# A change to a kernel

A Trainium2 kernel in raw Bass. Each change is traced through the code before it is run; then its result is given, and at the end why.

## The inputs

From the reference program:

~~~python
kernel_name = 'mk_xattn_ffn_d1_seqx_r8_5ba744'
~~~

The reference program's inputs, by name, type and shape:

~~~text
x: float32 [16, 256, 128]
ctx_768: float32 [16, 1601, 96]
L0_xattn_Wq: float32 [128, 1024]
L0_xattn_Wk: float32 [96, 1024]
L0_xattn_Wv: float32 [96, 1024]
L0_xattn_Wo: float32 [1024, 128]
L0_xattn_bo: float32 [128]
L0_ffn_router_weight: float32 [32, 128]
L0_ffn_router_bias: float32 [32]
L0_ffn_gate_w: float32 [32, 64, 128]
L0_ffn_up_w: float32 [32, 64, 128]
L0_ffn_down_w: float32 [32, 128, 64]
L0_ffn_shared_gate_w: float32 [128, 128]
L0_ffn_shared_up_w: float32 [128, 128]
L0_ffn_shared_down_w: float32 [128, 128]
~~~

## The kernel

This version passes the check below. Parts that the changes do not touch are left out, as marked.

~~~python
from contextlib import ExitStack
import concourse.bass as bass
from concourse import mybir
ALU = mybir.AluOpType
ACT = mybir.ActivationFunctionType
AX = mybir.AxisListType
F32 = mybir.dt.float32
F32R = mybir.dt.float32r
I32 = mybir.dt.int32
P = 128
BANK = 512
TOP_K, N_EGROUP, TOPK_EGROUP, ROUTE_SCALE = 4, 4, 2, 2.5
EPS = 1e-5
BIG = 1e30
def xattn_moe(nc, x, ctx, Wq, Wk, Wv, Wo, bo, router_w, router_b, gate_w, up_w, down_w,
              sh_gate_w, sh_up_w, sh_down_w, out):
    B, NQ, D = x.shape
    _, NC, DC = ctx.shape
    INNER = Wq.shape[1]
    DH = 64
    H = INNER // DH
    E, EI, _ = gate_w.shape
    SCALE = float(DH) ** -0.5
    assert D == P and NQ == 2 * P and H == 16 and EI * 2 == P and sh_gate_w.shape[0] == P
    GH = 4
    GQ = GH * NQ
    NGB = H // GH
    NG = B * NGB
    FULL = NC // P
    TAIL = NC - FULL * P
    S = FULL + 1
    QT = 4
    SPAD = NGB * QT
    MAXW = 402
    DOUBLES = 4 * MAXW - NC
    NM = 4 * (GQ // P)
    T = B * NQ // P
    NCH = T // 4
    NP = E // 2 + 1
    YW = D + 1
    OW = DC + 1
    stack = ExitStack()
    with stack:
        def sb(where, name, shape, dt=F32):
            return where.enter_context(nc.sbuf_tensor(name, shape, dt))
        def sem(name):
            return stack.enter_context(nc.semaphore(name))
# ... lines 48 to 59 left out
        xnT = sb(att, "xnT", [P, (B + 1) * NQ])
# ... lines 61 to 65 left out
        cT_hi = sb(att, "cT_hi", [OW, 2, SPAD * P], F32R)
        cT_lo = sb(att, "cT_lo", [DC, 2, SPAD * P], F32R)
        v_hi = sb(att, "v_hi", [P, 2, SPAD, OW], F32R)
        v_lo = sb(att, "v_lo", [P, 2, SPAD, OW], F32R)
        qT_hi = sb(att, "qT_hi", [OW, 2, GQ], F32R)
        qT_lo = sb(att, "qT_lo", [DC, 2, GQ], F32R)
        qT_max = sb(att, "qT_max", [DC, GQ], F32R)
# ... lines 73 to 75 left out
        oT = sb(att, "oT", [OW, GQ])
        with ExitStack() as early:
# ... lines 78 to 81 left out
            WT = sb(early, "WT", [P, 3, P])
        p_full = sb(att, "p_full", [P, 2, GQ])
        p_hi = sb(att, "p_hi", [P, 4, GQ], F32R)
        p_lo = sb(att, "p_lo", [P, 4, GQ], F32R)
# ... lines 86 to 117 left out
        st = stack.enter_context(nc.psum_tensor("st", [P, 2, 2, BANK], F32))
        op = stack.enter_context(nc.psum_tensor("op", [P, 2, BANK], F32))
        side = stack.enter_context(nc.psum_tensor("side", [P, 2, BANK], F32))
# ... lines 121 to 124 left out
        s_set = sem("buffers_preset")
# ... lines 126 to 135 left out
        s_abk = sem("weight_products_kept")
        s_As = sem("A_staged")
        s_cs = sem("context_staged")
        s_fill = sem("side_job_made")
        s_drain = sem("side_job_used")
        s_ch = sem("context_hi_kept")
        s_v = sem("values_split")
        s_qh = sem("queries_hi_kept")
        s_mc = sem("maxima_combined")
        s_ml = sem("maxima_row_landed")
        s_qk = sem("scores_made")
        s_ex = sem("probabilities_made")
        s_lo = sem("probabilities_lo_kept")
        s_pv = sem("output_accumulated")
        s_oe = sem("output_kept")
# ... lines 151 to 172 left out
        x_tok = x.rearrange("b (q p) d -> p (b q) d", p=P)
        out_tok = out.rearrange("b (q p) d -> p (b q) d", p=P)
        both = lambda t: t.rearrange("p a b -> p (a b)")
        J_Q, J_C, J_M = 0, 2, 3
        J_Y = [J_M + NM, J_M + NM + 1, J_M + NM + 3, J_M + NM + 4]
        J_T = J_M + NM + 2
        JOBS = J_T + 3
        J0_Q, J0_M, J0_T = NGB, NGB + 2, NGB + 2 + NM
        JOBS0 = J0_T + 1
        assert JOBS % 2 == 0
        def bank0(j):
            return side[:, j % 2, :]
        def bank(j):
            return side[:, (JOBS0 + j) % 2, :]
        a_ps, b_ps = (side[:, 1, :], op[:, 1, :]), (op[:, 0, :], st[:, 0, 1, :])
        def rows(s):
            return P if s < FULL else TAIL
        def groups(eng, body, before=None):
            with eng.Fori(0, B // 2) as bb:
                for par in range(2):
                    if before:
                        before(eng.snap(bb * 2 + par), bb, par)
                    with eng.Fori(0, NGB) as i:
                        body(eng.snap(bb * (2 * NGB) + (par * NGB) + i), bb * 2 + par, i, par)
        wturns = []
        hi_kept, lo_kept = 0, 1
        for lo in range(0, 3 * NP, 4):
            hi = min(lo + 4, 3 * NP)
# ... lines 201 to 204 left out
        def after_attention(eng):
            eng.wait_ge(s_drain, JOBS0 + JOBS * NG + GH)
            eng.wait_ge(s_v, NG + NGB)
            eng.wait_ge(s_As, NG + 1)
            eng.wait_ge(s_ml, 16 * NG + 16)
            for par in range(2):
                eng.wait_ge(s_nat[par], 48 * (B // 2 + 1))
        block = stack.enter_context(nc.Block())
        @block.sync
        def _(sp):
            sp.dma_start(x1[:, 2:T + 2, :], x_tok).then_inc(s_x, 16)
            def load_context(batch, par):
                src = ctx[batch, 0:FULL * P, :].rearrange("(p t) d -> p t d", t=FULL)
                sp.dma_start(nat[:, par, 0:FULL, :], src).then_inc(s_nat[par], 16)
                sp.dma_start(nat[0:TAIL, par, FULL, :], ctx[batch, FULL * P:NC, :]).then_inc(s_nat[par], 16)
                sp.dma_start(nat[TAIL:TAIL + DOUBLES, par, FULL, :],
                             ctx[batch, 0:DOUBLES, :]).then_inc(s_nat[par], 16)
            sp.wait_ge(s_set, 1)
            load_context(0, 0)
            sp.dma_start(Wq_sb[:, :], Wq).then_inc(s_w, 16)
            sp.dma_start(Wk_sb[:, :], Wk).then_inc(s_w, 16)
            sp.dma_start(Wv_sb[:, :], Wv).then_inc(s_w, 16)
            sp.dma_start(Wo_sb[:, :, :], Wo.rearrange("(c p) n -> p c n", p=P)).then_inc(s_w, 16)
            sp.dma_start(bo_rows[:, :], bo.rearrange("(a d) -> a d", a=1).to_broadcast([P, D])).then_inc(s_w, 16)
            load_context(1, 1)
            def send_max_row(used, slot):
                sp.wait_ge(s_drain, used)
                sp.dma_start(qT_hi[DC:OW, slot, :].bitcast(F32).rearrange("o (a b) -> o a b", b=P),
                             m_row[:, :].bitcast(F32)).then_inc(s_ml, 16)
            send_max_row(JOBS0, 0)
            def before(b, bb, par):
                sp.wait_ge(s_v, b * NGB + NGB)
                sp.wait_ge(s_cs, b * NGB + NGB)
                load_context((bb * 2 + (par + 2)) % B, par)
            def body(G, b, i, par):
                send_max_row(G * JOBS + (JOBS0 + J_T + 1), (i + 1) % 2)
            groups(sp, body, before)
            after_attention(sp)
            for k, (w, shared) in enumerate(((gate_w, sh_gate_w), (up_w, sh_up_w))):
                for two in range(2):
                    src = w.rearrange("(c t) i h -> t i c h", t=2)[two]
                    sp.dma_start(w_nat[two * EI:(two + 1) * EI, k, 0:NP - 1, :], src).then_inc(s_mw, 16)
                sp.dma_start(w_nat[:, k, NP - 1, :], shared).then_inc(s_mw, 16)
            sp.dma_start(w_nat[:, 2, 0:NP - 1, :].rearrange("p c (t i) -> p (c t) i", t=2),
                         down_w.rearrange("e h i -> h e i")).then_inc(s_mw, 16)
            sp.dma_start(w_nat[:, 2, NP - 1, :], sh_down_w).then_inc(s_mw, 16)
            sp.dma_start(rw_nat[:, :], router_w).then_inc(s_mw, 16)
            sp.dma_start(rb_rows[:, :], router_b.rearrange("(a e) -> a e", a=1).to_broadcast([P, E])).then_inc(s_mw, 16)
            with sp.Fori(0, NCH) as c:
                sp.wait_ge(s_fin, c + 2)
                sp.dma_start(out_tok[:, bass.ds(c * 4, 4), :], x1[:, bass.ds(c * 4 + 2, 4), :]).then_inc(s_out, 16)
            sp.wait_ge(s_out, 16 * NCH)
        @block.gpsimd
        def _(pool):
            steps = [0]
            def link(ins):
                steps[0] += 1
                ins.then_inc(s_plink, 1)
                pool.wait_ge(s_plink, steps[0])
            link(pool.memset(ident[:, :], 0.0))
            pool.affine_select(out=ident[:, :], in_=ident[:, :], compare_op=ALU.not_equal, fill=1.0,
                               base=0, pattern=[[-1, P]], channel_multiplier=1).then_inc(s_id, 1)
            pool.wait_ge(s_id, 1)
            def stage_A(g):
                pool.tensor_copy(A_stage[:, :, :], A_all[:, bass.ds(g * GH, GH), :]).then_inc(s_As, 1)
            def stage_context(i, par):
                pool.tensor_copy(c_stage[:, :, :], nat[:, par, bass.ds(i * QT, QT), :]).then_inc(s_cs, 1)
            def split_values(count, i, par):
                tiles = bass.ds(i * QT, QT)
                pool.tensor_copy(v_hi[:, par, tiles, 0:DC], nat[:, par, tiles, :]).then_inc(s_vh, 1)
                pool.wait_ge(s_vh, count + 1)
                pool.tensor_tensor(v_lo[:, par, tiles, 0:DC], nat[:, par, tiles, :],
                                   v_hi[:, par, tiles, 0:DC].bitcast(F32), ALU.subtract).then_inc(s_v, 1)
            pool.wait_ge(s_nat[0], 48)
            for i in range(NGB):
                if i:
                    pool.wait_ge(s_fill, i)
                stage_context(i, 0)
                split_values(i, i, 0)
            pool.wait_ge(s_abk, H // 2)
            stage_A(0)
            pool.wait_ge(s_fill, J0_Q + 2)
            def body(G, b, i, par):
                pool.wait_ge(s_fill, G * JOBS + (JOBS0 - JOBS + J_C + 1))
                stage_A((i + 1) % NGB)
                pool.wait_ge(s_nat[1 - par], (b // 2) * 48 + 48 * (par + 1))
                stage_context(i, 1 - par)
                pool.wait_ge(s_oe, G + 1)
                split_values(G + NGB, i, 1 - par)
            groups(pool, body)
            after_attention(pool)
            link(pool.memset(sel_plain[:, :, :], 0.0))
            pick = sel_plain[:, :, :].rearrange("p c (t i) -> p c t i", t=2)
            for base in (0, -E):
                link(pool.affine_select(out=pick, in_=pick, compare_op=ALU.not_equal, fill=1.0, base=base,
                                        pattern=[[-2, E // 2], [-1, 2], [0, EI]], channel_multiplier=1))
            pool.tensor_copy(sel[:, :, :], sel_plain[:, :, :]).then_inc(s_mp, 1)
            link(pool.iota(turn_i[:, :], pattern=[[-1, E]], base=E, channel_multiplier=0))
            pool.tensor_copy(turn[:, :], turn_i[:, :]).then_inc(s_mp, 1)
            pool.memset(w_cat[:, :, 2 * E:P], 0.0).then_inc(s_mp, 1)
        @block.tensor
        def _(pe):
            pe.sem_inc(s_xt, 1)
            pe.sem_inc(s_lg, 1)
            pe.wait_ge(s_id, 1)
            def turn_tokens(count):
                for u in range(2):
                    k = count + u
                    pe.wait_ge(s_xn, k + 1)
                    if u == 0:
                        pe.wait_ge(s_xT, count + 1)
                    for t in range(4):
                        mm = pe.transpose(st[:, u, 0, t * P:(t + 1) * P], xn[:, u, t, :], ident[:, :])
                    mm.then_inc(s_xt, 1)
            with pe.Fori(0, NCH // 2) as k:
                turn_tokens(k * 2)
            pe.wait_ge(s_w, 80)
            for c in range(H // 2):
# ... lines 323 to 330 left out
                for j in range(2):
                    r = slice(j * DH, (j + 1) * DH)
                    pe.matmul(a_ps[j][:, 0:DC], WT[r, 0, :], WT[r, 1, 0:DC], start=True, stop=True)
                    mm = pe.matmul(b_ps[j][0:DC, 0:P], WT[r, 2, 0:DC], Wo_sb[r, c, :], start=True, stop=True)
                mm.then_inc(s_ab, 1)
            pe.wait_ge(s_abk, H // 2)
            def turn_context(where, count):
                pe.wait_ge(s_cs, count)
                for t in range(QT):
                    mm = pe.transpose(where[0:DC, t * P:(t + 1) * P], c_stage[:, t, :], ident[:, :])
                mm.then_inc(s_fill, 1)
            def project_queries(where, k, batch):
                for h in range(2):
                    mm = pe.matmul(where[0:DC, h * NQ:(h + 1) * NQ], A_stage[:, 2 * k + h, :],
                                   xnT[:, bass.ds(batch * NQ, NQ)], start=True, stop=True)
                mm.then_inc(s_fill, 1)
            def max_scores(where, k, par):
                pe.matmul(where[:, 0:MAXW], qT_max[:, (k // 4) * P:(k // 4 + 1) * P],
                          cT_hi[0:DC, par, (k % 4) * MAXW:(k % 4 + 1) * MAXW],
                          start=True, stop=True).then_inc(s_fill, 1)
            def turn_maxima(where, g):
                pe.wait_ge(s_mc, g + 1)
                pe.transpose(where[0:NM // 4, 0:P], m_neg[:, :], ident[:, :]).then_inc(s_fill, 1)
            def bank_free0(j):
                pe.wait_ge(s_drain, j - 1)
            for i in range(NGB):
                if i >= 2:
                    bank_free0(i)
                turn_context(bank0(i), i + 1)
            pe.wait_ge(s_set, 11)
            pe.wait_ge(s_xT, NCH + 1)
            pe.wait_ge(s_As, 1)
            for k in range(2):
                bank_free0(J0_Q + k)
                project_queries(bank0(J0_Q + k), k, 0)
            pe.wait_ge(s_qh, 4)
            for k in range(NM):
                bank_free0(J0_M + k)
                max_scores(bank0(J0_M + k), k, 0)
            bank_free0(J0_T)
            turn_maxima(bank0(J0_T), 0)
            def scores(G, s, i, par):
                m = rows(s)
                keys = slice(s * P, s * P + m)
                for j in range(2):
                    cols = slice(j * BANK, (j + 1) * BANK)
                    o = st[0:m, s % 2, j, :]
                    pe.matmul(o, cT_hi[:, par, keys], qT_hi[:, i % 2, cols], start=True, stop=False)
                    pe.matmul(o, cT_hi[0:DC, par, keys], qT_lo[:, i % 2, cols], start=False, stop=False)
                    mm = pe.matmul(o, cT_lo[:, par, keys], qT_hi[0:DC, i % 2, cols], start=False, stop=True)
                mm.then_inc(s_qk, 1)
            def weigh(s, par):
                m = rows(s)
                for j in range(2):
                    cols = slice(j * BANK, (j + 1) * BANK)
                    o = op[0:OW, j, :]
                    pe.matmul(o, v_hi[0:m, par, s, :], p_hi[0:m, s % 4, cols], start=(s == 0), stop=False)
                    pe.matmul(o, v_hi[0:m, par, s, :], p_lo[0:m, s % 4, cols], start=False, stop=False)
                    mm = pe.matmul(o, v_lo[0:m, par, s, :], p_hi[0:m, s % 4, cols], start=False,
                                   stop=(s == S - 1))
                mm.then_inc(s_pv, 1)
            def project_head(where, h, g):
                for q in range(2):
                    at = h * NQ + q * P
                    mm = pe.matmul(where[:, q * YW:(q + 1) * YW], oT[:, at:at + P],
                                   B_all[:, g * GH + h, :], start=True, stop=True)
                mm.then_inc(s_fill, 1)
            def body(G, b, i, par):
                n = pe.snap(G * S)
                jobs = pe.snap(G * JOBS + JOBS0)
                def bank_free(j):
                    pe.wait_ge(s_drain, jobs + (j - 1))
                def qk(s):
                    if s == 0:
                        pe.wait_ge(s_ml, G * 16 + 16)
                    elif s >= 2:
                        pe.wait_ge(s_ex, n + (s - 1))
                    scores(G, s, i, par)
                def pv(s):
                    if s == 0:
                        pe.wait_ge(s_v, b * NGB + NGB)
                        pe.wait_ge(s_oe, G + 1)
                    pe.wait_ge(s_lo, n + (s + 1))
                    weigh(s, par)
                def queries(k):
                    bank_free(J_Q + k)
                    if k == 0:
                        pe.wait_ge(s_As, G + 2)
                    project_queries(bank(J_Q + k), k, b + (i + 1) // NGB)
                next_par = (par + (i + 1) // NGB) % 2
                made = [0]
                def maxima(count):
                    if made[0] == 0:
                        pe.wait_ge(s_qh, G * 4 + 8)
                    for _ in range(count):
                        k = made[0]
                        bank_free(J_M + k)
                        max_scores(bank(J_M + k), k, next_par)
                        made[0] += 1
                def head(h):
                    bank_free(J_Y[h])
                    project_head(bank(J_Y[h]), h, (i + (NGB - 1)) % NGB)
                qk(0)
                qk(1)
                queries(0)
                qk(2)
                queries(1)
                pv(0)
                qk(3)
                bank_free(J_C)
                turn_context(bank(J_C), G + (NGB + 1))
                pv(1)
                maxima(2)
                for s in range(4, 11):
                    qk(s)
                    maxima(2)
                    pv(s - 2)
                    maxima(2)
                qk(11)
                maxima(2)
                pv(9)
                head(0)
                qk(12)
                head(1)
                pv(10)
                bank_free(J_T)
                turn_maxima(bank(J_T), G + 1)
                pv(11)
                head(2)
                head(3)
                pv(12)
            groups(pe, body)
            pe.wait_ge(s_oe, NG + 1)
            for h in range(GH):
                pe.wait_ge(s_drain, JOBS0 + JOBS * NG + h - 1)
                project_head(bank(h), h, NGB - 1)
            after_attention(pe)
# ... lines 468 to 495 left out
            with pe.Fori(0, NCH) as c:
                n = pe.snap(c * NP)
                chunk = bass.ds(c * BANK, BANK)
                def three(o, k, p):
                    pe.matmul(o, gu_hi[:, k, p, :], x2T_hi[:, chunk], start=True, stop=False)
                    pe.matmul(o, gu_hi[:, k, p, :], x2T_lo[:, chunk], start=False, stop=False)
                    return pe.matmul(o, gu_lo[:, k, p, :], x2T_hi[:, chunk], start=False, stop=True)
                def down(p):
                    pe.wait_ge(s_hd, n + (p + 1))
                    if p == 0:
                        pe.wait_ge(s_fin, c + 1)
                    for t in range(4):
                        mm = pe.matmul(op[:, 0, t * P:(t + 1) * P], hid[:, p % 3, t * P:(t + 1) * P],
                                       dT[:, p, :], start=(p == 0 and t == 0), stop=(p == NP - 1),
                                       skip_group_check=True)
                    mm.then_inc(s_dn, 1)
                for p in range(NP):
# ... lines 513 to 518 left out
                    if p < NP - 1:
                        mm = pe.matmul(rep_ps[:, p % 2, :], sel[:, p, :], wT[:, chunk], start=True, stop=True)
                    mm.then_inc(s_up, 1)
                    if p >= 1:
                        down(p - 1)
                down(NP - 1)
        @block.scalar
        def _(act):
            act.sem_inc(s_xT, 1)
            act.sem_inc(s_oe, 1)
            act.sem_inc(s_ls, 1)
            act.wait_ge(s_var, 1)
            act.activation(std[:, :], var[:, :], ACT.Sqrt).then_inc(s_std, 1)
            with act.Fori(0, NCH // 2) as k:
                for u in range(2):
                    act.wait_ge(s_xt, k * 2 + (u + 2))
                    act.activation(xnT[:, bass.ds(k * (2 * BANK) + u * BANK, BANK)], st[:, u, 0, :],
                                   ACT.Copy).then_inc(s_xT, 1)
            def context_hi(where, i, par):
                act.activation(cT_hi[0:DC, par, bass.ds(i * BANK, BANK)], where[0:DC, :],
                               ACT.Copy).then_inc(s_ch, 1)
            def queries_hi(where, k, slot):
                cols = slice(k * BANK, (k + 1) * BANK)
                act.activation(qT_max[:, cols], where[0:DC, :], ACT.Copy).then_inc(s_qh, 1)
                act.activation(qT_hi[0:DC, slot, cols], where[0:DC, :], ACT.Copy).then_inc(s_qh, 1)
            act.wait_ge(s_set, 11)
            for i in range(NGB):
                act.wait_ge(s_fill, i + 1)
                context_hi(bank0(i), i, 0)
            for k in range(2):
                act.wait_ge(s_fill, J0_Q + k + 1)
                queries_hi(bank0(J0_Q + k), k, 0)
            act.preload_act_table(ACT.Exp)
            def body(G, b, i, par):
                n = act.snap(G * S)
                jobs = act.snap(G * JOBS + JOBS0)
                def exp(s):
                    m = rows(s)
                    act.wait_ge(s_qk, n + (s + 1))
                    if s >= 2:
                        act.wait_ge(s_lo, n + (s - 1))
                    act.activation(p_full[0:m, s % 2, :], both(st[0:m, s % 2]), ACT.Exp, scale=SCALE)
                    if s >= 4:
                        act.wait_ge(s_pv, n + (s - 3))
                    act.activation(p_hi[0:m, s % 4, :], both(st[0:m, s % 2]), ACT.Exp,
                                   scale=SCALE).then_inc(s_ex, 1)
                def queries(k):
                    act.wait_ge(s_fill, jobs + (J_Q + k + 1))
                    queries_hi(bank(J_Q + k), k, (i + 1) % 2)
                exp(0)
                exp(1)
                queries(0)
                exp(2)
                queries(1)
                exp(3)
                act.wait_ge(s_fill, jobs + (J_C + 1))
                context_hi(bank(J_C), i, 1 - par)
                for s in range(4, S):
                    exp(s)
                act.wait_ge(s_pv, n + S)
                act.activation(oT[:, :], both(op[0:OW]), ACT.Copy).then_inc(s_oe, 1)
            groups(act, body)
            after_attention(act)
            act.wait_ge(s_var, 2)
            act.activation(std[:, :], var[:, :], ACT.Sqrt).then_inc(s_std, 1)
            for j, (lo, cut, hi, _, _) in enumerate(wturns):
# ... lines 585 to 587 left out
                if cut > lo:
                    act.activation(gu[:, lo:cut, :], src[:, 0:cut - lo, :], ACT.Copy).then_inc(s_kh, 1)
                if hi > cut:
                    act.activation(dT[:, cut - 2 * NP:hi - 2 * NP, :], src[:, cut - lo:hi - lo, :],
                                   ACT.Copy).then_inc(s_kh, 1)
            with act.Fori(0, NCH // 2) as k:
                for u in range(2):
# ... lines 595 to 599 left out
                for u in range(2):
                    act.wait_ge(s_lg, k * 2 + (u + 2))
                    act.activation(score[:, bass.ds(k * 8 + u * 4, 4), :],
                                   side[:, 0, 0:4 * E].rearrange("p (a b) -> p a b", b=E),
                                   ACT.Exp, scale=-1.0).then_inc(s_ls, 1)
            for c in range(NCH):
                act.wait_ge(s_wf, c + 1)
                act.activation(wT[:, c * BANK:(c + 1) * BANK], side[:, 1, :], ACT.Copy).then_inc(s_wk, 1)
            with act.Fori(0, NCH) as c:
                n = act.snap(c * NP)
                for p in range(NP):
                    act.wait_ge(s_ga, n + (p + 1))
                    if p >= 2:
                        act.wait_ge(s_hd, n + (p - 1))
                    act.activation(act_g[:, p % 2, :], st[:, 0, p % 2, :], ACT.Silu).then_inc(s_si, 1)
        @block.vector
        def _(dve):
            dve.sem_inc(s_fin, 1)
            steps = [0]
            def link(ins):
                steps[0] += 1
                ins.then_inc(s_link, 1)
                dve.wait_ge(s_link, steps[0])
            def layernorm_stats(base, count):
                with dve.Fori(0, T) as t:
                    dve.bn_stats(stats[:, t, :], x1[:, t + 2, :]).then_inc(s_st, 1)
                dve.wait_ge(s_st, T * count)
                me, m2e, mo, m2o = (stats[:, :, j] for j in (1, 2, 4, 5))
                link(dve.tensor_tensor(mean[:, :], me, mo, ALU.add))
# ... lines 629 to 633 left out
                dve.scalar_tensor_tensor(var[:, :], dif[:, :], 0.25, var[:, :], ALU.mult,
                                         ALU.add).then_inc(s_var, 1)
                dve.wait_ge(s_std, count)
                link(dve.reciprocal(rstd[:, :], std[:, :]))
            def normalise(k, u, base):
                dve.wait_ge(s_xt, k * 2 + (base + 1))
                for t in range(4):
                    tile = k * 8 + (u * 4 + t)
                    ins = dve.tensor_scalar(xn[:, u, t, :], x1[:, tile + 2, :], mean[:, bass.ds(tile, 1)],
                                            rstd[:, bass.ds(tile, 1)], ALU.subtract, ALU.mult)
                ins.then_inc(s_xn, 1)
            for k, (ap, value) in enumerate((
                    (nat[:, :, :, :], 0.0), (B_all[DC:OW, :, :], 0.0), (cT_hi[DC:OW, :, :].bitcast(F32), 1.0),
                    (v_hi[:, :, :, DC:OW].bitcast(F32), 1.0), (v_lo[:, :, :, DC:OW].bitcast(F32), 0.0),
                    (xnT[:, B * NQ:(B + 1) * NQ], 0.0), (oT[0:DC, :], 0.0), (oT[DC:OW, :], 1.0),
                    (x1[:, 0:2, :], 0.0), (B_all[0:DC, :, D:YW], 0.0))):
                dve.memset(ap, value).then_inc(s_set, 1)
            dve.wait_ge(s_set, 2)
            dve.memset(B_all[DC:OW, :, D:YW], 1.0).then_inc(s_set, 1)
            dve.wait_ge(s_x, 16)
            layernorm_stats(0, 1)
# ... lines 655 to 661 left out
            for c in range(H // 2):
                dve.wait_ge(s_wt, c + 1)
                dve.tensor_copy(WT[:, 0, :], side[:, 0, 0:P])
                dve.tensor_copy(WT[:, 1, 0:DC], side[:, 0, P:P + DC])
                dve.tensor_copy(WT[:, 2, 0:DC], side[:, 0, 2 * P:2 * P + DC]).then_inc(s_wT, 1)
                if c == 0:
                    dve.wait_ge(s_set, 11)
                dve.wait_ge(s_ab, c + 1)
                for j in range(2):
                    dve.tensor_copy(A_all[:, 2 * c + j, :], a_ps[j][:, 0:DC])
                    ins = dve.tensor_copy(B_all[0:DC, 2 * c + j, 0:D], b_ps[j][0:DC, 0:P])
                ins.then_inc(s_abk, 1)
            def context_lo(where, count, i, par):
                dve.wait_ge(s_ch, count)
                cols = bass.ds(i * BANK, BANK)
                dve.tensor_tensor(cT_lo[:, par, cols], where[0:DC, :],
                                  cT_hi[0:DC, par, cols].bitcast(F32), ALU.subtract).then_inc(s_drain, 1)
            def queries_lo(where, count, k, slot):
                dve.wait_ge(s_qh, count)
                cols = slice(k * BANK, (k + 1) * BANK)
                dve.tensor_tensor(qT_lo[:, slot, cols], where[0:DC, :],
                                  qT_max[:, cols].bitcast(F32), ALU.subtract).then_inc(s_drain, 1)
            def reduce_max(where, filled, k):
                dve.wait_ge(s_fill, filled)
                dve.tensor_reduce(m_part[:, k:k + 1], where[:, 0:MAXW], AX.X, ALU.max).then_inc(s_drain, 1)
            def combine_max(reduced):
                dve.wait_ge(s_drain, reduced)
                dve.tensor_reduce(m_neg[:, :], m_part[:, :].rearrange("p (a b) -> p a b", b=4), AX.X,
                                  ALU.max, negate=True).then_inc(s_mc, 1)
            def keep_max_rows(where, filled):
                dve.wait_ge(s_fill, filled)
                dve.tensor_copy(m_row[:, :], where[0:NM // 4, 0:P]).then_inc(s_drain, 1)
            def add_head(where, filled, count, batch1):
                dve.wait_ge(s_fill, filled)
                ys = where[:, 0:2 * YW].rearrange("p (q y) -> p q y", q=2)
                dve.reciprocal(recip[:, :].rearrange("p (q y) -> p q y", q=2), ys[:, :, D:YW]).then_inc(s_rc, 1)
                dve.wait_ge(s_rc, count)
                for q in range(2):
                    tile = batch1 * 2 + q
                    ins = dve.scalar_tensor_tensor(x1[:, tile, :], ys[:, q, 0:D], recip[:, q:q + 1],
                                                   x1[:, tile, :], ALU.mult, ALU.add)
                ins.then_inc(s_drain, 1)
            for i in range(NGB):
                context_lo(bank0(i), i + 1, i, 0)
# ... lines 706 to 708 left out
                reduce_max(bank0(J0_M + k), J0_M + k + 1, k)
            combine_max(J0_M + NM)
            keep_max_rows(bank0(J0_T), J0_T + 1)
            def body(G, b, i, par):
                n = dve.snap(G * S)
                jobs = dve.snap(G * JOBS + JOBS0)
                batch1 = b + (i + (NGB - 1)) // NGB
                def lo(s):
                    m = rows(s)
                    dve.wait_ge(s_ex, n + (s + 1))
                    dve.tensor_tensor(p_lo[0:m, s % 4, :], p_full[0:m, s % 2, :],
                                      p_hi[0:m, s % 4, :].bitcast(F32), ALU.subtract).then_inc(s_lo, 1)
                made = [0]
                def maxima(count):
                    for _ in range(count):
                        k = made[0]
                        reduce_max(bank(J_M + k), jobs + (J_M + k + 1), k)
                        made[0] += 1
                def head(h):
                    dve.wait_ge(s_drain, jobs + J_Y[h])
                    add_head(bank(J_Y[h]), jobs + (J_Y[h] + 1), G * GH + (h + 1), batch1)
                lo(0)
                lo(1)
                queries_lo(bank(J_Q), G * 4 + 6, 0, (i + 1) % 2)
                lo(2)
                queries_lo(bank(J_Q + 1), G * 4 + 8, 1, (i + 1) % 2)
                context_lo(bank(J_C), G + (NGB + 1), i, 1 - par)
                maxima(2)
                for s in range(4, 11):
                    lo(s - 1)
                    maxima(4)
                lo(10)
                maxima(2)
                combine_max(jobs + (J_M + NM))
                head(0)
                head(1)
                lo(11)
                dve.wait_ge(s_ml, G * 16 + 16)
                keep_max_rows(bank(J_T), jobs + (J_T + 1))
                lo(12)
                head(2)
                head(3)
            groups(dve, body)
            for h in range(GH):
                dve.wait_ge(s_drain, JOBS0 + JOBS * NG + h)
                add_head(bank(h), JOBS0 + JOBS * NG + h + 1, NG * GH + h + 1, B)
            after_attention(dve)
# ... lines 756 to 781 left out
            EG = E // N_EGROUP
# ... lines 783 to 848 left out
_INS = ['x', 'ctx_768', 'L0_xattn_Wq', 'L0_xattn_Wk', 'L0_xattn_Wv', 'L0_xattn_Wo', 'L0_xattn_bo',
        'L0_ffn_router_weight', 'L0_ffn_router_bias', 'L0_ffn_gate_w', 'L0_ffn_up_w', 'L0_ffn_down_w',
        'L0_ffn_shared_gate_w', 'L0_ffn_shared_up_w', 'L0_ffn_shared_down_w']
def kernel(**inputs):
# ... lines 853 to 857 left out
    for name in _INS:
        a = np.ascontiguousarray(inputs[name])
        arrays[f"in_{name}"] = a
        args.append(nc.dram_tensor(f"in_{name}", a.shape, mybir.dt.from_np(a.dtype), kind="ExternalInput").ap())
    out = nc.dram_tensor("out_x", inputs["x"].shape, F32, kind="ExternalOutput").ap()
# ... lines 863 to 866 left out
~~~

## The check

Each version is built for the chip and then run in the instruction-level simulator with its race detector on. The run must end, and the outputs must be finite and agree with the reference within bounds. A version can fail by a data race, a semaphore race, a deadlock, NaN or inf, wrong values, a read of memory that it has not written, or a refusal by the build. The simulator fills memory that was never written with NaN and refuses most reads of bytes that still belong to an earlier tile.

## Change 1, to the kernel above

~~~diff
--- before.py
+++ after.py
@@ -173,12 +173,16 @@
         x_tok = x.rearrange("b (q p) d -> p (b q) d", p=P)
         out_tok = out.rearrange("b (q p) d -> p (b q) d", p=P)
         both = lambda t: t.rearrange("p a b -> p (a b)")
-        J_Q, J_C, J_M = 0, 2, 3
-        J_Y = [J_M + NM, J_M + NM + 1, J_M + NM + 3, J_M + NM + 4]
-        J_T = J_M + NM + 2
-        JOBS = J_T + 3
-        J0_Q, J0_M, J0_T = NGB, NGB + 2, NGB + 2 + NM
-        JOBS0 = J0_T + 1
+        SLOTS = {2: ("MM", "MM"), 3: ("MM", "MM"), 4: ("MC", "MM"), 5: ("MM", "MM"), 6: ("MM", "MM"),
+                 7: ("MM", "MY"), 8: ("MM", "MY"), 9: ("MM", "MY"), 10: ("MM", "MMY"), 11: ("", "T"),
+                 12: ("", "QQ")}
+        order = "".join(a + b for a, b in SLOTS.values())
+        job_at = {kind: [j for j, o in enumerate(order) if o == kind] for kind in "MCYTQ"}
+        assert len(job_at["M"]) == NM
+        J_Q, J_C, J_M, J_T, J_Y = job_at["Q"], job_at["C"][0], job_at["M"], job_at["T"][0], job_at["Y"]
+        JOBS = len(order)
+        J0_Q, J0_M, J0_T, J0_Q1 = NGB, NGB + 2, NGB + 2 + NM, NGB + 3 + NM
+        JOBS0 = J0_Q1 + 2
         assert JOBS % 2 == 0
         def bank0(j):
             return side[:, j % 2, :]
@@ -187,13 +191,17 @@
         a_ps, b_ps = (side[:, 1, :], op[:, 1, :]), (op[:, 0, :], st[:, 0, 1, :])
         def rows(s):
             return P if s < FULL else TAIL
-        def groups(eng, body, before=None):
+        def slot(s):
+            return s % 3 if s < S - 1 else 3
+        def groups(eng, body, before=None, peel=0):
             with eng.Fori(0, B // 2) as bb:
                 for par in range(2):
                     if before:
                         before(eng.snap(bb * 2 + par), bb, par)
-                    with eng.Fori(0, NGB) as i:
+                    with eng.Fori(0, NGB - peel) as i:
                         body(eng.snap(bb * (2 * NGB) + (par * NGB) + i), bb * 2 + par, i, par)
+                    for i in range(NGB - peel, NGB):
+                        body(eng.snap(bb * (2 * NGB) + (par * NGB + i)), bb * 2 + par, i, par)
         wturns = []
         hi_kept, lo_kept = 0, 1
         for lo in range(0, 3 * NP, 4):
@@ -205,7 +213,7 @@
         def after_attention(eng):
             eng.wait_ge(s_drain, JOBS0 + JOBS * NG + GH)
             eng.wait_ge(s_v, NG + NGB)
-            eng.wait_ge(s_As, NG + 1)
+            eng.wait_ge(s_As, NG + 2)
             eng.wait_ge(s_ml, 16 * NG + 16)
             for par in range(2):
                 eng.wait_ge(s_nat[par], 48 * (B // 2 + 1))
@@ -231,7 +239,7 @@
                 sp.wait_ge(s_drain, used)
                 sp.dma_start(qT_hi[DC:OW, slot, :].bitcast(F32).rearrange("o (a b) -> o a b", b=P),
                              m_row[:, :].bitcast(F32)).then_inc(s_ml, 16)
-            send_max_row(JOBS0, 0)
+            send_max_row(J0_T + 1, 0)
             def before(b, bb, par):
                 sp.wait_ge(s_v, b * NGB + NGB)
                 sp.wait_ge(s_cs, b * NGB + NGB)
@@ -284,11 +292,12 @@
             pool.wait_ge(s_abk, H // 2)
             stage_A(0)
             pool.wait_ge(s_fill, J0_Q + 2)
+            stage_A(1)
             def body(G, b, i, par):
-                pool.wait_ge(s_fill, G * JOBS + (JOBS0 - JOBS + J_C + 1))
-                stage_A((i + 1) % NGB)
+                pool.wait_ge(s_fill, G * JOBS + JOBS0)
                 pool.wait_ge(s_nat[1 - par], (b // 2) * 48 + 48 * (par + 1))
                 stage_context(i, 1 - par)
+                stage_A((i + 2) % NGB)
                 pool.wait_ge(s_oe, G + 1)
                 split_values(G + NGB, i, 1 - par)
             groups(pool, body)
@@ -306,6 +315,7 @@
         def _(pe):
             pe.sem_inc(s_xt, 1)
             pe.sem_inc(s_lg, 1)
+            pe.sem_inc(s_pv, 1)
             pe.wait_ge(s_id, 1)
             def turn_tokens(count):
                 for u in range(2):
@@ -345,8 +355,9 @@
                                    xnT[:, bass.ds(batch * NQ, NQ)], start=True, stop=True)
                 mm.then_inc(s_fill, 1)
             def max_scores(where, k, par):
-                pe.matmul(where[:, 0:MAXW], qT_max[:, (k // 4) * P:(k // 4 + 1) * P],
-                          cT_hi[0:DC, par, (k % 4) * MAXW:(k % 4 + 1) * MAXW],
+                tile, part = k % (NM // 4), k // (NM // 4)
+                pe.matmul(where[:, 0:MAXW], qT_max[:, tile * P:(tile + 1) * P],
+                          cT_hi[0:DC, par, part * MAXW:(part + 1) * MAXW],
                           start=True, stop=True).then_inc(s_fill, 1)
             def turn_maxima(where, g):
                 pe.wait_ge(s_mc, g + 1)
@@ -369,7 +380,11 @@
                 max_scores(bank0(J0_M + k), k, 0)
             bank_free0(J0_T)
             turn_maxima(bank0(J0_T), 0)
-            def scores(G, s, i, par):
+            pe.wait_ge(s_As, 2)
+            for k in range(2):
+                bank_free0(J0_Q1 + k)
+                project_queries(bank0(J0_Q1 + k), k, 0)
+            def scores(s, i, par):
                 m = rows(s)
                 keys = slice(s * P, s * P + m)
                 for j in range(2):
@@ -384,9 +399,9 @@
                 for j in range(2):
                     cols = slice(j * BANK, (j + 1) * BANK)
                     o = op[0:OW, j, :]
-                    pe.matmul(o, v_hi[0:m, par, s, :], p_hi[0:m, s % 4, cols], start=(s == 0), stop=False)
-                    pe.matmul(o, v_hi[0:m, par, s, :], p_lo[0:m, s % 4, cols], start=False, stop=False)
-                    mm = pe.matmul(o, v_lo[0:m, par, s, :], p_hi[0:m, s % 4, cols], start=False,
+                    pe.matmul(o, v_hi[0:m, par, s, :], p_hi[0:m, slot(s), cols], start=(s == 0), stop=False)
+                    pe.matmul(o, v_hi[0:m, par, s, :], p_lo[0:m, slot(s), cols], start=False, stop=False)
+                    mm = pe.matmul(o, v_lo[0:m, par, s, :], p_hi[0:m, slot(s), cols], start=False,
                                    stop=(s == S - 1))
                 mm.then_inc(s_pv, 1)
             def project_head(where, h, g):
@@ -401,65 +416,51 @@
                 def bank_free(j):
                     pe.wait_ge(s_drain, jobs + (j - 1))
                 def qk(s):
-                    if s == 0:
-                        pe.wait_ge(s_ml, G * 16 + 16)
-                    elif s >= 2:
-                        pe.wait_ge(s_ex, n + (s - 1))
-                    scores(G, s, i, par)
+                    pe.wait_ge(s_ex, n + (s - 1))
+                    scores(s, i, par)
                 def pv(s):
                     if s == 0:
                         pe.wait_ge(s_v, b * NGB + NGB)
                         pe.wait_ge(s_oe, G + 1)
-                    pe.wait_ge(s_lo, n + (s + 1))
+                    pe.wait_ge(s_lo, n + (s + 2))
                     weigh(s, par)
-                def queries(k):
-                    bank_free(J_Q + k)
-                    if k == 0:
-                        pe.wait_ge(s_As, G + 2)
-                    project_queries(bank(J_Q + k), k, b + (i + 1) // NGB)
                 next_par = (par + (i + 1) // NGB) % 2
-                made = [0]
-                def maxima(count):
-                    if made[0] == 0:
-                        pe.wait_ge(s_qh, G * 4 + 8)
-                    for _ in range(count):
-                        k = made[0]
-                        bank_free(J_M + k)
-                        max_scores(bank(J_M + k), k, next_par)
-                        made[0] += 1
-                def head(h):
-                    bank_free(J_Y[h])
-                    project_head(bank(J_Y[h]), h, (i + (NGB - 1)) % NGB)
-                qk(0)
-                qk(1)
-                queries(0)
-                qk(2)
-                queries(1)
-                pv(0)
-                qk(3)
-                bank_free(J_C)
-                turn_context(bank(J_C), G + (NGB + 1))
-                pv(1)
-                maxima(2)
-                for s in range(4, 11):
-                    qk(s)
-                    maxima(2)
-                    pv(s - 2)
-                    maxima(2)
-                qk(11)
-                maxima(2)
-                pv(9)
-                head(0)
-                qk(12)
-                head(1)
-                pv(10)
-                bank_free(J_T)
-                turn_maxima(bank(J_T), G + 1)
-                pv(11)
-                head(2)
-                head(3)
-                pv(12)
-            groups(pe, body)
+                made = dict.fromkeys("MCYTQ", 0)
+                def side_jobs(kinds):
+                    for kind in kinds:
+                        k = made[kind]
+                        j = job_at[kind][k]
+                        made[kind] += 1
+                        pe.wait_ge(s_drain, jobs + (j - 1))
+                        if kind == "M":
+                            if k == 0:
+                                pe.wait_ge(s_qh, G * 4 + 8)
+                            max_scores(bank(j), k, next_par)
+                        elif kind == "C":
+                            turn_context(bank(j), G + (NGB + 1))
+                        elif kind == "Y":
+                            project_head(bank(j), k, (i + (NGB - 1)) % NGB)
+                        elif kind == "T":
+                            turn_maxima(bank(j), G + 1)
+                        else:
+                            if k == 0:
+                                pe.wait_ge(s_As, G + 3)
+                            project_queries(bank(j), k, b + (i + 2) // NGB)
+                for t in range(2, S):
+                    qk(t)
+                    side_jobs(SLOTS[t][0])
+                    pv(t - 2)
+                    side_jobs(SLOTS[t][1])
+                pv(S - 2)
+                pe.wait_ge(s_ml, G * 16 + 32)
+                pe.wait_ge(s_ex, n + S)
+                scores(0, (i + 1) % 2, next_par)
+                pv(S - 1)
+                scores(1, (i + 1) % 2, next_par)
+            pe.wait_ge(s_ml, 16)
+            scores(0, 0, 0)
+            scores(1, 0, 0)
+            groups(pe, body, peel=1)
             pe.wait_ge(s_oe, NG + 1)
             for h in range(GH):
                 pe.wait_ge(s_drain, JOBS0 + JOBS * NG + h - 1)
@@ -525,7 +526,6 @@
         @block.scalar
         def _(act):
             act.sem_inc(s_xT, 1)
-            act.sem_inc(s_oe, 1)
             act.sem_inc(s_ls, 1)
             act.wait_ge(s_var, 1)
             act.activation(std[:, :], var[:, :], ACT.Sqrt).then_inc(s_std, 1)
@@ -548,36 +548,39 @@
             for k in range(2):
                 act.wait_ge(s_fill, J0_Q + k + 1)
                 queries_hi(bank0(J0_Q + k), k, 0)
+            for k in range(2):
+                act.wait_ge(s_fill, J0_Q1 + k + 1)
+                queries_hi(bank0(J0_Q1 + k), k, 1)
+            act.wait_ge(s_set, 12)
             act.preload_act_table(ACT.Exp)
+            def keep_output(steps):
+                act.wait_ge(s_pv, steps + 1)
+                act.activation(oT[:, :], both(op[0:OW]), ACT.Copy).then_inc(s_oe, 1)
             def body(G, b, i, par):
                 n = act.snap(G * S)
                 jobs = act.snap(G * JOBS + JOBS0)
                 def exp(s):
                     m = rows(s)
                     act.wait_ge(s_qk, n + (s + 1))
-                    if s >= 2:
-                        act.wait_ge(s_lo, n + (s - 1))
+                    if s != 1:
+                        act.wait_ge(s_lo, n + (max(s - 2, -1) + 2))
                     act.activation(p_full[0:m, s % 2, :], both(st[0:m, s % 2]), ACT.Exp, scale=SCALE)
-                    if s >= 4:
-                        act.wait_ge(s_pv, n + (s - 3))
-                    act.activation(p_hi[0:m, s % 4, :], both(st[0:m, s % 2]), ACT.Exp,
+                    if 3 <= s < S - 1:
+                        act.wait_ge(s_pv, n + (s - 1))
+                    act.activation(p_hi[0:m, slot(s), :], both(st[0:m, s % 2]), ACT.Exp,
                                    scale=SCALE).then_inc(s_ex, 1)
-                def queries(k):
-                    act.wait_ge(s_fill, jobs + (J_Q + k + 1))
-                    queries_hi(bank(J_Q + k), k, (i + 1) % 2)
                 exp(0)
-                exp(1)
-                queries(0)
-                exp(2)
-                queries(1)
-                exp(3)
-                act.wait_ge(s_fill, jobs + (J_C + 1))
-                context_hi(bank(J_C), i, 1 - par)
-                for s in range(4, S):
+                keep_output(n)
+                for s in range(1, S):
                     exp(s)
-                act.wait_ge(s_pv, n + S)
-                act.activation(oT[:, :], both(op[0:OW]), ACT.Copy).then_inc(s_oe, 1)
+                    if "C" in SLOTS.get(s + 1, ("",))[0]:
+                        act.wait_ge(s_fill, jobs + (J_C + 1))
+                        context_hi(bank(J_C), i, 1 - par)
+                for k in range(2):
+                    act.wait_ge(s_fill, jobs + (J_Q[k] + 1))
+                    queries_hi(bank(J_Q[k]), k, i % 2)
             groups(act, body)
+            keep_output(NG * S)
             after_attention(act)
             act.wait_ge(s_var, 2)
             act.activation(std[:, :], var[:, :], ACT.Sqrt).then_inc(s_std, 1)
@@ -614,6 +617,7 @@
                     act.activation(act_g[:, p % 2, :], st[:, 0, p % 2, :], ACT.Silu).then_inc(s_si, 1)
         @block.vector
         def _(dve):
+            dve.sem_inc(s_lo, 1)
             dve.sem_inc(s_fin, 1)
             steps = [0]
             def link(ins):
@@ -671,6 +675,7 @@
                     dve.tensor_copy(A_all[:, 2 * c + j, :], a_ps[j][:, 0:DC])
                     ins = dve.tensor_copy(B_all[0:DC, 2 * c + j, 0:D], b_ps[j][0:DC, 0:P])
                 ins.then_inc(s_abk, 1)
+            dve.memset(op[0:OW, :, :], 0.0).then_inc(s_set, 1)
             def context_lo(where, count, i, par):
                 dve.wait_ge(s_ch, count)
                 cols = bass.ds(i * BANK, BANK)
@@ -683,6 +688,7 @@
                                   qT_max[:, cols].bitcast(F32), ALU.subtract).then_inc(s_drain, 1)
             def reduce_max(where, filled, k):
                 dve.wait_ge(s_fill, filled)
+                k = k % (NM // 4) * 4 + k // (NM // 4)
                 dve.tensor_reduce(m_part[:, k:k + 1], where[:, 0:MAXW], AX.X, ALU.max).then_inc(s_drain, 1)
             def combine_max(reduced):
                 dve.wait_ge(s_drain, reduced)
@@ -709,6 +715,8 @@
                 reduce_max(bank0(J0_M + k), J0_M + k + 1, k)
             combine_max(J0_M + NM)
             keep_max_rows(bank0(J0_T), J0_T + 1)
+            for k in range(2):
+                queries_lo(bank0(J0_Q1 + k), 2 * k + 6, k, 1)
             def body(G, b, i, par):
                 n = dve.snap(G * S)
                 jobs = dve.snap(G * JOBS + JOBS0)
@@ -716,38 +724,35 @@
                 def lo(s):
                     m = rows(s)
                     dve.wait_ge(s_ex, n + (s + 1))
-                    dve.tensor_tensor(p_lo[0:m, s % 4, :], p_full[0:m, s % 2, :],
-                                      p_hi[0:m, s % 4, :].bitcast(F32), ALU.subtract).then_inc(s_lo, 1)
-                made = [0]
-                def maxima(count):
-                    for _ in range(count):
-                        k = made[0]
-                        reduce_max(bank(J_M + k), jobs + (J_M + k + 1), k)
-                        made[0] += 1
-                def head(h):
-                    dve.wait_ge(s_drain, jobs + J_Y[h])
-                    add_head(bank(J_Y[h]), jobs + (J_Y[h] + 1), G * GH + (h + 1), batch1)
+                    dve.tensor_tensor(p_lo[0:m, slot(s), :], p_full[0:m, s % 2, :],
+                                      p_hi[0:m, slot(s), :].bitcast(F32), ALU.subtract).then_inc(s_lo, 1)
+                made = dict.fromkeys("MCYTQ", 0)
+                def side_jobs(kinds):
+                    for kind in kinds:
+                        k = made[kind]
+                        j = job_at[kind][k]
+                        made[kind] += 1
+                        filled = jobs + (j + 1)
+                        if kind == "M":
+                            reduce_max(bank(j), filled, k)
+                            if k == NM - 1:
+                                combine_max(filled)
+                        elif kind == "C":
+                            context_lo(bank(j), G + (NGB + 1), i, 1 - par)
+                        elif kind == "Y":
+                            dve.wait_ge(s_drain, jobs + j)
+                            add_head(bank(j), filled, G * GH + (k + 1), batch1)
+                        elif kind == "T":
+                            dve.wait_ge(s_ml, G * 16 + 16)
+                            keep_max_rows(bank(j), filled)
+                        else:
+                            queries_lo(bank(j), G * 4 + (10 + 2 * k), k, i % 2)
                 lo(0)
-                lo(1)
-                queries_lo(bank(J_Q), G * 4 + 6, 0, (i + 1) % 2)
-                lo(2)
-                queries_lo(bank(J_Q + 1), G * 4 + 8, 1, (i + 1) % 2)
-                context_lo(bank(J_C), G + (NGB + 1), i, 1 - par)
-                maxima(2)
-                for s in range(4, 11):
-                    lo(s - 1)
-                    maxima(4)
-                lo(10)
-                maxima(2)
-                combine_max(jobs + (J_M + NM))
-                head(0)
-                head(1)
-                lo(11)
-                dve.wait_ge(s_ml, G * 16 + 16)
-                keep_max_rows(bank(J_T), jobs + (J_T + 1))
-                lo(12)
-                head(2)
-                head(3)
+                for t in range(2, S):
+                    lo(t - 1)
+                    if t == S - 1:
+                        lo(t)
+                    side_jobs(SLOTS[t][0] + SLOTS[t][1])
             groups(dve, body)
             for h in range(GH):
                 dve.wait_ge(s_drain, JOBS0 + JOBS * NG + h)
~~~

### Trace

1. The diff, in order.
- `SLOTS`/`order`/`job_at` replace the job constants. `J0_Q1` and `JOBS0` are renumbered, which touches s_fill, s_drain and the two `side` banks.
- `slot(s)` re-indexes p_hi/p_lo. `groups` gains `peel`. The s_As total is NG+2.
- sync: the first max row waits for `J0_T + 1`.
- pool: `stage_A` runs two groups ahead, with a new fill wait.
- tensor: `sem_inc(s_pv, 1)`, max jobs ordered by part, queries for group 1 up front, `scores(0)` and `scores(1)` of the next group at the end of the body, peel=1.
- scalar: initial s_oe increment removed; `keep_output` moved after exp(0) of the next group; s_lo/s_pv waits shifted; wait s_set 12.
- vector: `sem_inc(s_lo, 1)`, memset of `op[0:OW]` to 0.0, m_part remap, side jobs, `queries_lo` for group 1.

2. Job counts. M per slot 2..10: 4,4,3,4,4,3,3,3,4 = 32 = NM. With C, four Y, T and two Q this is 40 = JOBS, as before. C is j=9, T 37, Q 38 and 39. J0_T=38, J0_Q1=39, JOBS0=41. Bank parity is (41+j)%2, continuing bank0(40)=0 with bank 1. The counts agree.

3. Is p_hi overwritten while PE reads it? s_pv starts at 1. exp(3) waits n+2, so pv(0) is done; exp(11) waits n+10, so pv(8) is done. exp(12) uses slot 3, whose reader pv(12) of the last group is behind keep_output's n+1. exp(0) writes slot 0, last read by pv(9). It waits for s_qk of scores(0), issued after pv(11), and the skill's TensorE page says matmuls complete in program order. For p_full, s_lo starts at 1: exp(s) waits n+s, so lo(s-2) is done, and exp(0) waits n+1. Closed.

4. Are st and qT safe for the early scores? `pe.wait_ge(s_ex, n + S)` covers exp(11) and exp(12), the readers of st[1] and st[0]. s_ml G*16+32 is the row for group G+1, sent after T drains. Body G writes queries of G+2 into slot i%2 after exp(12), hence after scores(12) of G. s_qh is 8 before body 0; body G adds to 4G+10 and 4G+12, the two counts `queries_lo` waits for. qT_max is rewritten only after Q's s_fill, behind every M job. Closed.

5. Context and maxima. With i=3, chunk 3 (columns 1536..2047) arrives at j=9. Part 3 (1206..1607) is first read at k=24, far beyond j=11, where the bank wait implies C has drained. The m_part column k%8*4 + k//8 equals tile*4+part. combine_max waits for its own last reduce at s_drain = filled. The T job waits s_mc G+2, from one initial combine plus G+1. Closed.

6. Does the schedule hang? At t, PE's first side jobs need drains from t-1, after lo(t-2). Its second jobs need DVE past lo(t-1), which needs scores(t-1), lo(t-3) and pv(t-4), all issued. At t=12, lo(12) needs exp(12), which needs only qk(12) and lo(10). T drains at t=11, so SP sends the row before `scores(0)`. PE's C at t=4 needs s_cs G+5; pool stages after s_fill G*40+41, all earlier jobs. stage_A makes G+3, as Q waits. exp(3) needs pv(1), which is issued before C. No cycle.

7. Peel and last trip. Python i=3 gives next_par=(par+1)%2, slot 0, head group 2, query batch b+1 at most B, the zeroed xnT columns. The unused last scores are finite. Closed.

8. s_oe. The initial increment is gone, but keep_output in body G makes s_oe G+1 once group G-1's output is kept, and the last call makes NG+1. v and op reuse waits still mean the same. So in body 0 keep_output runs with s_pv=1 from `sem_inc`, before any pv, and it writes all of oT from op.

9. What is in op then? `dve.memset(op[0:OW, :, :], 0.0)` follows DVE's last reads of the weight products, whose PE writes s_ab orders. fp32 writes by VectorE to PSUM are legal, and ScalarE waits s_set 12. So neither a race nor an unwritten read. The value, however, is 0 on every row, including row DC, which is the softmax denominator.

10. Question: does that zero reach a divisor? The old start kept `oT[0:DC]`=0 and `(oT[DC:OW, :, ], 1.0)`, a dummy output with denominator 1. Now `act.activation(oT[:, :], both(op[0:OW]), ACT.Copy)` replaces the 1 by 0 before PE's body 0 Y jobs, since pv(0) waits s_oe 1 and the first Y is in slot 7. Column D of `project_head` is the sum over 65 rows of oT times B_all[:, h, D]. B_all[0:DC, :, D] is 0 and B_all[DC, :, D] is 1, so ys[:, :, D] = oT[DC] = 0.

11. Following it: `dve.reciprocal(recip..., ys[:, :, D:YW])` takes 1/0 = inf in all four Y jobs. Then `scalar_tensor_tensor` forms 0 * inf + x1, which is NaN. At G=0, batch1 = 0 + (0+3)//4 = 0, so tiles 0 and 1 of x1 receive it. These are the padding tiles; layernorm reads t+2 and the output reads from tile 2 on. At G=1 batch1 is 1 and oT holds a real group with a positive denominator. The NaN stays out of `out`, but inf and NaN are produced on the way on every schedule. No printed line skips Y in body 0 or restores row DC to 1.

12. Weighing. The waits, slots, banks and job numbers close. The one certain fault is the zero denominator in the first body's dummy heads: inf in recip, then NaN in x1's padding. The remaining doubt is whether a non-finite value confined to padding is counted; the check names finite outputs, while a simulator watching instruction results stops at the reciprocal. The forecast is a non-finite value on the way.

Verdict before the run: it produces NaN or inf (chance of passing: 14 in 100).

### Result

The version failed with a data race.

~~~text
RaceCondition: Single-core race (core 0)
WRITE(op) without proper synchronization with prior op READ(op) which is DVE instruction #138, but this WRITE is only synchronized with DVE instructions through #136.
Prior Instruction I-3786 : DVE TensorCopy out=[dt.float32@B_all_set+1806:[[2064, 96], [1, 128]]] in=[dt.float32@op_set:[[1024, 96], [1, 128]]] 
Current Instruction I-3789 : DVE Memset out=[dt.float32@op_set:[[1024, 97], [1, 1024]]] mode=Const constant=0  update:S[buffers_preset]++1
~~~

## Trying a fix

The detector refuses memset I-3789, which writes `op`, because copy I-3786 (DVE #138) may still be reading it. Offset 1806 is 14 rows of 129, so the copy is `B_all[0:DC, 2 * c + j, 0:D]` at c=7, j=0, reading `op[:, 0, :]`. DVE was known complete only through #136. `s_ab` orders PE's writes, not these reads, so the added memset line set the race off; program order alone does not order it. The repair needs a DVE wait for `s_abk` at H // 2, whose last increment comes from the later j=1 copy. That is the narrowest place. The same line also zeroes row DC, the denominator of steps 10 and 11, so that row has to be 1.0.

~~~diff
--- before.py
+++ after.py
@@ -676,5 +676,7 @@
                     ins = dve.tensor_copy(B_all[0:DC, 2 * c + j, 0:D], b_ps[j][0:DC, 0:P])
                 ins.then_inc(s_abk, 1)
-            dve.memset(op[0:OW, :, :], 0.0).then_inc(s_set, 1)
+            dve.wait_ge(s_abk, H // 2)
+            dve.memset(op[0:DC, :, :], 0.0)
+            dve.memset(op[DC:OW, :, :], 1.0).then_inc(s_set, 1)
             def context_lo(where, count, i, par):
                 dve.wait_ge(s_ch, count)
~~~

The wait covers every copy out of `op`, and PE never needs the memset to reach its own increments, so no cycle appears. The two memsets touch disjoint partitions; only the second increments `s_set`, after the first in DVE order, so 12 stays the right count. The dummy heads then divide by 1 and add 0, as before. The remaining risk is a second race in the reordered schedule, hidden because the run stopped early; the recounted waits make that unlikely. Chance of passing: 84 in 100.

The patched version passed the check.

The pass confirms that the wait on `s_abk` clears the race and that no second fault stopped the run; the patched version was not run on a chip. It cures the fault and keeps the change's schedule. The 1.0 row was not tested alone. "PE never needs the memset to reach its own increments" is true of its `s_ab` increments, on which the new wait depends. It is not true of later ones: body 0's `pe.wait_ge(s_oe, G + 1)` needs `keep_output`, which is behind `act.wait_ge(s_set, 12)`. No cycle follows, since PE has made its `s_ab` increments earlier.

## Why change 1 failed

The rule comes from the message: program order on DVE does not order a write after an earlier read for this checker. Before the change, op's next writer was PE, behind `pe.wait_ge(s_abk, H // 2)`.

Chip harm is unclear. The Trainium skill's PSUM page calls the VectorE queue strict FIFO. Its VectorE page measures stale same-engine reads after writes, removed by one intervening op; the case here is a write after a read. Two copies stand between the reported read and the write. The first of them, the j=1 copy of `a_ps[j]`, also reads `op`, in its other bank, and one copy stands between it and the memset. Harm is therefore unlikely.

The trace in hindsight. Step 9 went wrong: "follows DVE's last reads of the weight products, whose PE writes s_ab orders ... So neither a race nor an unwritten read." It took "follows" as completion on DVE and checked only the PE side. The printed loop shows an increment of `s_abk` on its last copy and no DVE wait for it. The `link` helper, which waits after each dependent step on the same engine, shows that the code pays for such order.

Steps 10 and 11 trace a second hazard by arithmetic: inf in `recip` and NaN in x1's padding tiles. The failing run stopped earlier, so whether the check would object to it is not known. The patched version does not have it, since row DC of op is preset to 1.0. Step 12 ranked it first only because step 9 had dismissed the race, and its "The waits, slots, banks and job numbers close" is false for the same reason.

Step 6 says exp(3) needs pv(1). Its wait is n + 2 with s_pv starting at 1, so it needs pv(0), as step 3 says. The no-deadlock argument survives. Step 10 sums over 65 rows of oT. The message shows 96 partitions for `0:DC` and 97 for `0:OW`, so the sum runs over 97 rows. The zero denominator is unaffected.

To carry over. When a change adds a VectorE write to a buffer that earlier VectorE instructions read, find a wait that proves those readers complete. The increment may be their own, that of a later VectorE compute instruction, as here, or another engine's that is itself ordered after such an increment. A semaphore that orders only the buffer's producer, or program order on the engine alone, does not satisfy this checker.
